# A change to a kernel

A Trainium2 kernel in raw Bass. Each change is traced through the code before it is run; then its result is given, and at the end why.

## The inputs

From the reference program:

~~~python
kernel_name = 'mk_decoder_postln_d1_seqx_r4_85ff9e'
~~~

The reference program's inputs, by name, type and shape:

~~~text
x: float32 [32, 128, 256]
ctx_1024: float32 [32, 128, 256]
L0_attn_W_in: float32 [1024, 256]
L0_attn_W_conv: float32 [512, 1, 4]
L0_attn_b_conv: float32 [512]
L0_attn_W_x: float32 [32, 512]
L0_attn_W_dt: float32 [512, 512]
L0_attn_b_dt: float32 [512]
L0_attn_W_out: float32 [256, 512]
L0_attn_A_log: float32 [512, 16]
L0_attn_D: float32 [512]
L0_xattn_w_q: float32 [256, 256]
L0_xattn_b_q: float32 [256]
L0_xattn_w_k: float32 [256, 256]
L0_xattn_b_k: float32 [256]
L0_xattn_w_v: float32 [256, 256]
L0_xattn_b_v: float32 [256]
L0_xattn_w_o: float32 [256, 256]
L0_xattn_b_o: float32 [256]
L0_ffn_w1: float32 [1024, 256]
L0_ffn_b1: float32 [1024]
L0_ffn_w2: float32 [256, 1024]
L0_ffn_b2: float32 [256]
~~~

## The kernel

This version passes the check below. Parts that the changes do not touch are left out, as marked.

~~~python
import concourse.bass as bass
from concourse import mybir
from contextlib import ExitStack
def decoder_layer(nc, xT_d, x_d, ctxT_d, w_inT_d, w_conv_d, b_conv_d, w_xT_d, w_dtT_d, b_dt_d, w_outT_d,
                  A_log_d, D_d, wq_d, bq_d, wk_d, bk_d, wv_d, bv_d, wo_d, bo_d, w1_d, b1_d, w2_d, b2_d,
                    out_d, x2_d, b_rows_d, wints_d):
    fp32, bf16 = mybir.dt.float32, mybir.dt.bfloat16
    ALU, ACT, AX = mybir.AluOpType, mybir.ActivationFunctionType, mybir.AxisListType
    SEQS, L, DM = x_d.shape
    P = 128
    KM = DM // P
    DI = w_dtT_d.shape[0]
    C = DI // P
    NS = A_log_d.shape[1]
    TAPS = w_conv_d.shape[1]
    B = 4
    TOK = B * L
    TILES = SEQS // B
    H, DH = 16, DM // 16
    HG = 4
    NG = H // HG
    HP = P // DH
    VW = DH + 1
    CT = 32
    FF = w1_d.shape[0]
    FC = FF // P
    PAD = TAPS - 1
    BG = 4
    N_CONSTS_V = 7
    NP = NS // 2
    LN_EPS = 1e-5
    Q_EPS = 1e-8
    BIG = 2.0 ** 60
    MAGIC = 1.5 * 2.0 ** 23
    MASKED = -4.0e9
    ctx = ExitStack()
    with ctx:
        def sb(name, shape, dt=fp32):
            return ctx.enter_context(nc.sbuf_tensor(name, shape, dt))
        def sem(name):
            return ctx.enter_context(nc.semaphore(name))
# ... lines 42 to 44 left out
        w_out = sb("w_out", [P, C, DM])
# ... lines 46 to 50 left out
        A = sb("A", [P, C, NS])
# ... lines 52 to 66 left out
        xres = sb("xres", [P, B, DM])
# ... lines 68 to 70 left out
        xg = sb("xg", [P, 2, C, 2, TOK])
# ... lines 72 to 82 left out
        r1 = xres
# ... lines 84 to 92 left out
        KB = sb("KB", [P, 2, KM, HP, L])
# ... lines 94 to 96 left out
        PT = sb("PT", [P, 2, HG, L])
# ... lines 98 to 146 left out
        bank = [ctx.enter_context(nc.psum_tensor(f"bank{i}", [P, 512], fp32)) for i in range(8)]
# ... lines 148 to 155 left out
        xres_in = sem("xres_in")
# ... lines 157 to 198 left out
        y_done = sem("y_done")
        wout_full = sem("wout_full")
        r1_done = sem("r1_done")
        ln_stats = [sem("ln1_stats"), sem("ln2_stats")]
        ln_mv = [sem("ln1_mv"), sem("ln2_mv")]
# ... lines 204 to 216 left out
        ot_full = sem("ot_full")
        ot_copied = sem("ot_copied")
        oq_full = sem("oq_full")
        rden_done = sem("rden_done")
# ... lines 221 to 258 left out
        class Tile:
            def __init__(self, r, k):
                self.r, self.k = r, k
                self.t = 2 * r + k
                self.half = r + k // 2
                self.slot = k % 2
            def next(self):
                return Tile(self.r, self.k + 1)
            def prev(self):
                return Tile(self.r, self.k - 1)
        def counted(eng, count):
            eng.reg_add(count, count, 1)
            return eng.snap(count)
        FIRST, LAST = Tile(0, 0), Tile(TILES // 2 - 1, 1)
        def main_loop(eng, step):
            step(FIRST, True, False)
            with eng.Fori(0, (TILES - 2) // 2) as r:
                for k in (1, 2):
                    step(Tile(r, k), True, True)
            step(LAST, False, True)
        def ffn_loop(eng, first_product, second_product):
            def chunks(g):
                for f in range(FC):
                    first_product(g, f)
            def sequences(g):
                for b in range(B):
                    second_product(g, b)
            chunks(FIRST)
            with eng.Fori(0, (TILES - 2) // 2) as r:
                for k in range(2):
                    chunks(Tile(r, k + 1))
                    sequences(Tile(r, k))
            chunks(LAST)
            sequences(LAST.prev())
            sequences(LAST)
        SLOTS = C * NS
        LEAD = 2
        FRONT_AT = (0, 11, 24, 33)
        FRONT_PIECES = 9
        KV_AT = {2: 0, 18: 1, 42: 2, 44: 3}
        DT_AT = (51, 3, 19, 35)
        DT_PIECES = 6
        B_AT = 46
        ATT_AT = (3, 14, 26, 37)
        ATT_PIECES = 27
        def front_pieces(p):
            return [(chunk, p - at) for chunk, at in enumerate(FRONT_AT) if 0 <= p - at < FRONT_PIECES]
        def dt_piece(p):
            for chunk, at in enumerate(DT_AT):
                if 0 <= p - at < DT_PIECES:
                    return chunk, p - at, chunk == 0
            return None
        def att_pieces(p):
            return [(b, p - at) for b, at in enumerate(ATT_AT) if 0 <= p - at < ATT_PIECES]
        def chunk_before(t, c):
            return (t, c - 1) if c else (t.prev(), C - 1)
        def ahead(t, p, has_next):
            c, n = divmod(p + LEAD, NS)
            if c < C:
                return t, c, n
            return (t.next(), 0, n) if has_next else None
        def rows(dram):
            return dram.rearrange("(k p) n -> p k n", p=P)
        WEIGHTS = [(w1raw, rows(w1_d)), (w2raw, rows(w2_d)), (w_in[:, :, :], rows(w_inT_d)),
                   (w_dt[:, :, :], rows(w_dtT_d)), (w_out[:, :, :], rows(w_outT_d)),
                   (w_xb[:, :, :], rows(w_xT_d)[:, :, NS:2 * NS]),
                   (cw[:, :, :], rows(w_conv_d)), (A[:, :, :], rows(A_log_d))]
        WEIGHTS += [(w_att[:, i, :, :], rows(w)) for i, w in enumerate((wq_d, wk_d, wv_d, wo_d))]
        WEIGHTS += [(dst[:, :], src) for dst, src in
                    ((cb, b_conv_d), (bdt, b_dt_d), (Dc, D_d), (bq, bq_d), (bk, bk_d), (b1, b1_d))]
        WEIGHTS += [(dst[:, :], src.partition_broadcast(P)) for dst, src in ((bv, bv_d), (bo, bo_d))]
        ALL_WEIGHTS = 16 * len(WEIGHTS)
        @block.sync
        def _(sp):
            def load_xT(f):
                sp.dma_start(xT[:, f.slot, :, :], rows(xT_d)[:, :, bass.ds(f.t * TOK, TOK)]).then_inc(xT_in[f.slot], 16)
            def load_ctx(f):
                sp.dma_start(ctxT[:, :, :], rows(ctxT_d)[:, :, bass.ds(f.t * TOK, TOK)]).then_inc(ctx_in, 16)
            def load_xres(f):
                sp.dma_start(xres[:, :, :], x_d.rearrange("s l d -> l s d")[:, bass.ds(f.t * B, B), :])\
                    .then_inc(xres_in, 16)
            def store_b(f):
                sp.wait_ge(b_copied, f.t + 1)
                sp.dma_start(b_rows_d[bass.ds(f.t, 1), :, :].rearrange("a n t -> (a n) t"), b_sb[:, :])\
                    .then_inc(b_stored, 16)
                sp.wait_ge(b_stored, 16 * (f.t + 1))
            def spread_b(f, g, first):
                if not first:
                    sp.wait_ge(u_done, NS * (C * f.t - 1) + BG * (g + 1))
                sp.dma_start(Bb[:, BG * g:BG * g + BG, :],
                             b_rows_d[bass.ds(f.t, 1), BG * g:BG * g + BG, :].rearrange("a n t -> (a n) t")
                             .partition_broadcast(P)).then_inc(b_spread[g], 16)
            def key_blocks(a, b, first=False):
                if b == 0:
                    sp.wait_ge(wq_stored, 16)
                    sp.wait_ge(kv_copied, C * a.t + C)
                    if first:
                        sp.wait_ge(blocks_zero, 1)
                if b >= 2 or not first:
                    sp.wait_ge(s_full, NG * (B * a.t + b - 1))
                for m in range(KM):
                    for h in range(HP):
                        sp.dma_start(KB[DH * h:DH * h + DH, b % 2, m, h, :],
                                     kT[DH * h:DH * h + DH, m, b * L:b * L + L]).then_inc(kb_in[b % 2], 16)
            def store_x2(a, b):
                sp.wait_ge(x2_done, B * a.t + b + 1)
                sp.dma_start(x2_d[bass.ds(B * a.t + b, 1), :, :].rearrange("a l d -> (a l) d"), x2[:, b % 2, :])\
                    .then_inc(x2_stored[b % 2], 16)
# ... lines 367 to 423 left out
            for b in range(2, B):
                store_x2(LAST, b)
            sp.wait_ge(s_full, NG * SEQS)
            sp.dma_start(wq_flat, wints_d).then_inc(wq_back, 16)
            for s in range(2):
                sp.wait_ge(x2_stored[s], 16 * SEQS // 2)
            sp.dma_start(x2all[:, SEQS - B:, :], x2_d.rearrange("s l d -> l s d")[:, SEQS - B:, :])\
                .then_inc(x2_back, 16)
            with sp.Fori(0, TILES // 2) as r:
                for k in range(2):
                    g = Tile(r, k)
                    sp.wait_ge(x3_done, B * g.t + B)
                    sp.dma_start(out_d.rearrange("s l d -> l s d")[:, bass.ds(B * g.t, B), :], x3[k])\
                        .then_inc(out_stored[k], 16)
            for s in range(2):
                sp.wait_ge(out_stored[s], 16 * TILES // 2)
        @block.gpsimd
        def _(pool):
            nc.gpsimd.memset(identf[:, :], 0.0).then_inc(consts, 1)
            nc.gpsimd.memset(mask[:, :, :], 0.0).then_inc(consts, 1)
            pool.wait_ge(consts, 2)
            nc.gpsimd.affine_select(out=identf[:, :], in_=identf[:, :], compare_op=ALU.not_equal, fill=1.0,
                                    base=0, pattern=[[-1, P]], channel_multiplier=1).then_inc(consts, 1)
            nc.gpsimd.affine_select(out=mask[:, :, :], in_=mask[:, :, :], compare_op=ALU.is_ge, fill=MASKED,
                                    base=0, pattern=[[0, HG], [-1, L]], channel_multiplier=1).then_inc(consts, 1)
            pool.wait_ge(consts, 4)
            nc.gpsimd.tensor_copy(identb[:, :], identf[:, :]).then_inc(consts, 1)
            def silu(f, chunk, has_prev):
                pool.wait_ge(sg_done, C * f.t + chunk + 1)
                if chunk == 0 and has_prev:
                    pool.wait_ge(wout_full, 2 * (f.t - 1))
                nc.gpsimd.tensor_tensor(xg[:, f.slot, chunk, :, :], zz[:, :, :], sg[:, :, :], ALU.mult)\
                    .then_inc(xg_done, 1)
            def dt_x(t, c):
                pool.wait_ge(dt_done, C * t.t + c + 1)
                nc.gpsimd.tensor_tensor(v[:, c % 2, :], dt[:, c % 2, :], xg[:, t.slot, c, 0, :], ALU.mult)\
                    .then_inc(v_done, 1)
            def drive(t, c, n, first=False):
                s = NS * (C * t.t + c) + n
                if n == 0:
                    pool.wait_ge(v_done, C * t.t + c + 1)
                if c == 0 and n % BG == 0:
                    pool.wait_ge(b_spread[n // BG], 16 * (t.t + 1))
                if not (first and c == 0 and n < 4):
                    pool.wait_ge(scan_done, s - 3)
                nc.gpsimd.tensor_tensor(u[:, n % 4, :], v[:, c % 2, :], Bb[:, n, :], ALU.mult).then_inc(u_done, 1)
            def x1_bias(a, b):
                pool.wait_ge(x1_done, B * a.t + b + 1)
                nc.gpsimd.tensor_tensor(x1b[:, b % 2, :], x1[:, :], bo[:, :], ALU.add).then_inc(x1b_done, 1)
            def step(t, has_next, has_prev):
                for p in range(SLOTS):
                    at = ahead(t, p, has_next)
                    if at:
                        drive(*at, first=not has_prev and at[0] is t)
                    if has_prev:
                        for b, piece in att_pieces(p):
                            if piece == 5:
                                x1_bias(t.prev(), b)
                    if has_next:
                        for chunk, piece in front_pieces(p):
                            if piece == 8:
                                silu(t.next(), chunk, has_prev)
                    at = dt_piece(p)
                    if at and at[1] == 5 and (has_next or not at[2]):
                        dt_x(t.next() if at[2] else t, at[0])
            pool.wait_ge(wq_copied, 8)
            pool.wait_ge(wq_stored, 16)
            nc.gpsimd.memset(KB[:, :, :, :, :], 0.0).then_inc(blocks_zero, 1)
            for c in range(C):
                silu(FIRST, c, False)
            dt_x(FIRST, 0)
            for n in range(LEAD):
                drive(FIRST, 0, n, first=True)
            main_loop(pool, step)
            for b in range(B):
                x1_bias(LAST, b)
            pool.wait_ge(run_max, TILES)
            nc.gpsimd.partition_all_reduce(g1, mxs[:, B:B + 1], P, bass.bass_isa.ReduceOp.max).then_inc(g1_done, 1)
            pool.wait_ge(hmax_done, 1)
            nc.gpsimd.partition_all_reduce(g2, hmax, P, bass.bass_isa.ReduceOp.max).then_inc(g2_done, 1)
            pool.wait_ge(b2q_done, 1)
            pool.wait_ge(x2_back, 16 * TILES)
            with pool.Fori(0, TILES) as g:
                pool.wait_ge(r3_done, B * g)
                nc.gpsimd.tensor_tensor(x2b, x2all[:, bass.ds(B * g, B), :],
                                        b2q.unsqueeze(1).to_broadcast([P, B, DM]), ALU.add).then_inc(x2b_done, 1)
        @block.scalar
        def _(act):
# ... lines 512 to 514 left out
            for i in range(8):
                act.wait_ge(wq_full, i + 1)
                src = bank[4 + i % 4][:, 0:KM * P].bitcast(bf16)
                if i < 4:
                    nc.scalar.copy(w1q[:, :, 2 * i * P:(2 * i + 2) * P], src.rearrange("p (k f) -> p k f", k=KM))\
                        .then_inc(wq_copied, 1)
                else:
                    nc.scalar.copy(w2q[:, 2 * (i - 4):2 * (i - 4) + 2, :], src.rearrange("p (f o) -> p f o", f=2))\
                        .then_inc(wq_copied, 1)
# ... lines 524 to 542 left out
            def b_copy(f):
                act.wait_ge(bp_full, f.t + 1)
                act.wait_ge(b_stored, 16 * f.t)
                nc.scalar.copy(b_sb[:, :], fb[0:NS, :]).then_inc(b_copied, 1)
            def dt_stage(t, c, piece, has_prev):
                j = C * t.t + c
                if piece == 1:
                    act.wait_ge(dtp_full, j + 1)
                    act.wait_ge(dt_done, j)
                    if c or has_prev:
                        act.wait_ge(y_done, j - 1)
                    nc.scalar.activation(e2[:, :], fb[:, :], ACT.Exp, bias=bdt[:, c:c + 1]).then_inc(dt_exp, 1)
                if piece == 3:
                    act.wait_ge(dt_cut, j + 1)
                    nc.scalar.activation(e2[:, :], e2[:, :], ACT.Ln, bias=1.0).then_inc(dt_ln, 1)
            def keys(t, m, has_prev):
                act.wait_ge(kv_full, C * t.t + KM + m + 1)
                if has_prev and m == 0:
                    for s in range(2):
                        act.wait_ge(kb_in[s], 16 * H * (B // 2) * t.t)
                nc.scalar.activation(kT[:, m, :], fb[:, :], ACT.Identity, bias=bk[:, m:m + 1])\
                    .then_inc(kv_copied, 1)
            def decay(t, c, n, first=False):
                s = NS * (C * t.t + c) + n
                if n == 0:
                    act.wait_ge(dt_done, C * t.t + c + 1)
                if not (first and c == 0 and n < 4):
                    act.wait_ge(scan_done, s - 3)
                nc.scalar.activation(dA[:, n % 4, :].rearrange("p (b l) -> p b l", b=B)[:, :, 1:],
                                     dt[:, c % 2, :].rearrange("p (b l) -> p b l", b=B)[:, :, 1:],
                                     ACT.Exp, scale=A[:, c, n:n + 1]).then_inc(dA_done, 1)
            def norm(which, i):
                act.wait_ge(ln_mv[which], i + 1)
                nc.scalar.activation(lv[which][:, :], mv[which][:, 1:2], ACT.Ln, bias=eps[:, :])\
                    .then_inc(ln_lv[which], 1)
                act.wait_ge(ln_lv[which], i + 1)
                nc.scalar.activation(rs[which][:, :], lv[which][:, :], ACT.Exp, scale=-0.5).then_inc(ln_rs[which], 1)
            def exps(i, g):
                act.wait_ge(max_done, NG * i + g + 1)
                for h in range(HG):
                    nc.scalar.activation(Pr[:, g % 2, h, :], sbank[g % 2][:, h * L:h * L + L], ACT.Exp,
                                         bias=nmax[:, g % 2, h:h + 1]).then_inc(exp_done, 1)
            def pt_copy(i, g):
                act.wait_ge(pt_full, NG * i + g + 1)
                nc.scalar.copy(PT[:, g % 2, :, :], pb[:, :].rearrange("p (h l) -> p h l", h=HG)).then_inc(pt_copied, 1)
            def ot_copy(i, g):
                act.wait_ge(ot_full, NG * i + g + 1)
                nc.scalar.copy(OTs[:, g, :], ob[:, 0:L]).then_inc(ot_copied, 1)
            def attention(a, b, n):
                i = B * a.t + b
                if n == 3:
                    norm(0, i)
                if n == 6:
                    act.wait_ge(x1T_full, i + 1)
                    nc.scalar.copy(x1T[:, :, :], pb[:, 0:KM * L].rearrange("p (k l) -> p k l", k=KM))\
                        .then_inc(x1T_copied, 1)
                if n == 8:
                    act.wait_ge(q_full, i + 1)
                    for m in range(KM):
                        nc.scalar.activation(qT[:, m, :], ob[:, m * L:m * L + L], ACT.Identity,
                                             bias=bq[:, m:m + 1], scale=float(DH) ** -0.5).then_inc(q_copied, 1)
                if 15 <= n < 15 + NG:
                    ot_copy(i, n - 15)
                if 13 <= n < 13 + NG:
                    pt_copy(i, n - 13)
                if 11 <= n < 11 + NG:
                    exps(i, n - 11)
                if n == 22:
                    act.wait_ge(ont_full, i + 1)
                    nc.scalar.copy(OnT, ab[:, 0:KM * L].rearrange("p (k l) -> p k l", k=KM))\
                        .then_inc(ont_copied, 1)
                if n == 25:
                    norm(1, i)
# ... lines 616 to 646 left out
            def xq_copy(g):
                act.wait_ge(xqt_full, g + 1)
                nc.scalar.copy(xqT[:, :, g * TOK:g * TOK + TOK],
                               bank[4 + g % 2][:, :].bitcast(bf16).rearrange("p (k t) -> p k t", k=KM))\
                    .then_inc(xqt_copied, 1)
# ... lines 652 to 662 left out
            def relu_h(g, f):
                i = FC * g.t + f
                act.wait_ge(h_full, i + 1)
                if f >= 2 or g is not FIRST:
                    act.wait_ge(hq_done, i - 1)
                nc.scalar.activation(hr[:, f % 2, :], bank[f % 4][:, :], ACT.Relu, bias=b1h[:, f:f + 1],
                                     scale=sc1h[:, f:f + 1]).then_inc(h_relu, 1)
            def norm3(g, b):
                i = B * g.t + b
                act.wait_ge(f_mv, i + 1)
                nc.scalar.activation(lv3[:, b:b + 1], mv3[:, 2 * b + 1:2 * b + 2], ACT.Ln, bias=eps[:, :])\
                    .then_inc(f_lv, 1)
                act.wait_ge(f_lv, i + 1)
                nc.scalar.activation(rs3[:, b:b + 1], lv3[:, b:b + 1], ACT.Exp, scale=-0.5).then_inc(f_rs, 1)
            ffn_loop(act, relu_h, norm3)
        @block.vector
        def _(dve):
# ... lines 680 to 684 left out
            def link(ins):
                links[0] += 1
                ins.then_inc(f_link, 1)
                dve.wait_ge(f_link, links[0])
            steps = [0]
            def wstep(ins):
                steps[0] += 1
                ins.then_inc(wq_step, 1)
                dve.wait_ge(wq_step, steps[0])
# ... lines 694 to 702 left out
            for raw, ints, steps_, recip, n_out, wide in ((w1raw, w1i, sw1, rw1, FC, DM), (w2raw, w2i, sw2, rw2, KM, FF)):
# ... lines 704 to 706 left out
                for o in range(n_out):
                    wstep(nc.vector.tensor_scalar(raw[:, o, :], raw[:, o, :], recip[:, o:o + 1], MAGIC, ALU.mult, ALU.add))
                wstep(nc.vector.tensor_scalar(raw, raw, MAGIC - 128.0, MAGIC + 127.0, ALU.max, ALU.min))
                wstep(nc.vector.tensor_scalar(ints, raw, MAGIC, None, ALU.subtract))
            def front(f, chunk, piece):
                j = C * f.t + chunk
                if 1 <= piece <= TAPS:
                    tap = TAPS - piece
                    if piece == 1:
                        dve.wait_ge(x_copied, j + 1)
                        dve.wait_ge(xg_done, j)
                    else:
                        dve.wait_ge(conv_step, TAPS * j + piece - 1)
                    acc = zz[:, 0, :].rearrange("p (b l) -> p b l", b=B)
                    src = pad[:, :, tap:tap + L]
                    if piece == 1:
                        ins = nc.vector.tensor_scalar(acc, src, cw[:, chunk, tap:tap + 1], cb[:, chunk:chunk + 1],
                                                      ALU.mult, ALU.add)
                    else:
                        ins = nc.vector.scalar_tensor_tensor(acc, src, cw[:, chunk, tap:tap + 1], acc,
                                                             ALU.mult, ALU.add)
                    ins.then_inc(conv_step, 1)
                if piece == 6:
                    dve.wait_ge(sg_exp, j + 1)
                    nc.vector.tensor_scalar(sg[:, :, :], sg[:, :, :], BIG, 0.0, ALU.min, ALU.max).then_inc(sg_cut, 1)
            def dt_stage(t, c, piece, has_prev):
                j = C * t.t + c
                if piece == 2:
                    dve.wait_ge(dt_exp, j + 1)
                    nc.vector.tensor_scalar(e2[:, :], e2[:, :], BIG, 0.0, ALU.min, ALU.max).then_inc(dt_cut, 1)
                if piece == 4:
                    dve.wait_ge(dt_ln, j + 1)
                    if has_prev or c >= 2:
                        dve.wait_ge(dA_done, NS * (j - 1))
                        dve.wait_ge(v_done, j - 1)
                    nc.vector.scalar_tensor_tensor(dt[:, c % 2, :], fb[:, :], bdt[:, c:c + 1], e2[:, :],
                                                   ALU.add, ALU.max).then_inc(dt_done, 1)
            def values(t, pair, has_prev):
                dve.wait_ge(kv_full, C * t.t + pair + 1)
                for i in range(2):
                    ins = nc.vector.tensor_tensor(Va[:, t.slot, 2 * pair + i, :, 0:DH],
                                                  fb[:, i * DM:i * DM + DM].rearrange("p (h d) -> p h d", h=H),
                                                  bv[:, :].rearrange("p (h d) -> p h d", h=H), ALU.add)
                ins.then_inc(kv_copied, 1)
            def scan(t, c, n, has_prev):
                s = NS * (C * t.t + c) + n
                if n % 2 and (has_prev or c or n > 1):
                    dve.wait_ge(pair_done, NP * (C * t.t + c) + n // 2)
                dve.wait_ge(dA_done, s + 1)
                dve.wait_ge(u_done, s + 1)
                dst = hodd[:, :] if n % 2 else he[:, n // 2 % 2, :]
                nc.vector.tensor_tensor_scan(dst, dA[:, n % 4, :], u[:, n % 4, :], 0.0, ALU.mult, ALU.add)\
                    .then_inc(scan_done, 1)
            def add_pair(t, c, k, has_prev):
                q = NP * (C * t.t + c) + k
                dve.wait_ge(scan_done, 2 * q + 2)
                if has_prev or c or k >= 4:
                    dve.wait_ge(sum_done, q - 3)
                nc.vector.tensor_tensor(hs[:, k % 4, :], hodd[:, :], he[:, k % 2, :], ALU.add).then_inc(pair_done, 1)
            def gate(t, c):
                j = C * t.t + c
                dve.wait_ge(sum_done, NP * j + NP)
                nc.vector.scalar_tensor_tensor(y1[:, :], xg[:, t.slot, c, 0, :], Dc[:, c:c + 1], ysum[:, :],
                                               ALU.mult, ALU.add).then_inc(y1_done, 1)
                dve.wait_ge(y1_done, j + 1)
                nc.vector.tensor_tensor(xg[:, t.slot, c, 1, :], y1[:, :], xg[:, t.slot, c, 1, :], ALU.mult)\
                    .then_inc(y_done, 1)
            def residual1(a, pair):
                dve.wait_ge(wout_full, 2 * a.t + pair + 1)
                if pair == 0:
                    dve.wait_ge(xres_in, 16 * (a.t + 1))
                nc.vector.tensor_tensor(r1[:, 2 * pair:2 * pair + 2, :],
                                        bank[pair][:, :].rearrange("p (s d) -> p s d", s=2),
                                        xres[:, 2 * pair:2 * pair + 2, :], ALU.add).then_inc(r1_done, 1)
            def norm(which, row):
                nc.vector.bn_stats(st[which][:, :], row).then_inc(ln_stats[which], 1)
                value = counted(dve, norms[which])
                dve.wait_ge(consts_v, N_CONSTS_V)
                dve.wait_ge(ln_stats[which], value)
                nc.vector.bn_aggr(mv[which][:, :], st[which][:, :]).then_inc(ln_mv[which], 1)
            def normed(which, i, dst, row, done):
                dve.wait_ge(ln_rs[which], i + 1)
                nc.vector.tensor_scalar(dst, row, mv[which][:, 0:1], rs[which][:, :], ALU.subtract, ALU.mult)\
                    .then_inc(done, 1)
            def attention(a, b, n):
                i = B * a.t + b
                if n in (1, 2) and b == 0:
                    residual1(a, n - 1)
                if n == 2:
                    if b == 0:
                        dve.wait_ge(r1_done, 2 * a.t + 2)
                    norm(0, r1[:, b, :])
                if n == 4:
                    if b:
                        dve.wait_ge(x1b_done, i)
                    normed(0, i, x1[:, :], r1[:, b, :], x1_done)
                if 10 <= n < 10 + NG:
                    g = n - 10
                    dve.wait_ge(s_full, NG * i + g + 1)
                    nc.vector.tensor_reduce(nmax[:, g % 2, :], sbank[g % 2][:, :].rearrange("p (h l) -> p h l", h=HG),
                                            AX.X, ALU.max, negate=True).then_inc(max_done, 1)
                if n == 20:
                    dve.wait_ge(oq_full, i + 1)
                    heads = ab[:, :].rearrange("p (h w) -> p h w", h=H)
                    nc.vector.reciprocal(rden[:, :].unsqueeze(2), heads[:, :, DH:DH + 1]).then_inc(rden_done, 1)
                    dve.wait_ge(rden_done, i + 1)
                    nc.vector.tensor_tensor(On.rearrange("p (h d) -> p h d", h=H), heads[:, :, 0:DH],
                                            rden[:, :].unsqueeze(2).to_broadcast([P, H, DH]), ALU.mult)\
                        .then_inc(on_done, 1)
                if n == 24:
                    dve.wait_ge(wo_full, i + 1)
                    dve.wait_ge(x1b_done, i + 1)
                    nc.vector.tensor_tensor(r2[:, b % 2, :], ab[:, 0:DM], x1b[:, b % 2, :], ALU.add).then_inc(r2_done, 1)
                    dve.wait_ge(r2_done, i + 1)
                    norm(1, r2[:, b % 2, :])
                if n == 26:
                    if b >= 2:
                        dve.wait_ge(x2_stored[b % 2], 16 * (2 * a.t + b // 2))
                    else:
                        dve.wait_ge(x2_stored[b % 2], 16 * (2 * a.t))
                    normed(1, i, x2[:, b % 2, :], r2[:, b % 2, :], x2_done)
                    dve.wait_ge(x2_done, i + 1)
                    nc.vector.tensor_reduce(mxs[:, b:b + 1], x2[:, b % 2, :], AX.X, ALU.max).then_inc(mx_done, 1)
                    if b == B - 1:
                        dve.wait_ge(mx_done, i + 1)
                        nc.vector.tensor_reduce(mxs[:, B:B + 1], mxs[:, :], AX.X, ALU.max).then_inc(run_max, 1)
            def step(t, has_next, has_prev):
                for p in range(SLOTS):
                    c, n = divmod(p, NS)
                    scan(t, c, n, has_prev)
                    if n % 2 == 0 and n:
                        add_pair(t, c, n // 2 - 1, has_prev)
                    if n == 0 and (c or has_prev):
                        add_pair(*chunk_before(t, c), NP - 1, True)
                    if n == 2 and (c or has_prev):
                        gate(*chunk_before(t, c))
                    if has_prev:
                        for b, piece in att_pieces(p):
                            attention(t.prev(), b, piece)
                    if p in KV_AT and KV_AT[p] < 2:
                        values(t, KV_AT[p], has_prev)
                    if has_next:
                        for chunk, piece in front_pieces(p):
                            front(t.next(), chunk, piece)
                    at = dt_piece(p)
                    if at and (has_next or not at[2]):
                        dt_stage(t.next() if at[2] else t, *at[:2], has_prev or at[2])
            for c in range(C):
                for piece in (1, 2, 3, 4, 6):
# ... lines 856 to 869 left out
            link(nc.vector.tensor_tensor(t8, b1[:, :], r8, ALU.mult))
            link(nc.vector.tensor_scalar(t8, t8, MAGIC, MAGIC, ALU.add, ALU.subtract))
            link(nc.vector.tensor_tensor(b1q, t8, sc1, ALU.mult))
            nc.vector.memset(onesf, 1.0).then_inc(sw2d_done, 1)
# ... lines 874 to 876 left out
            for g in range(TILES):
                dve.wait_ge(xr_relu, g + 1)
                nc.vector.tensor_scalar(xr, xr, 255.0, MAGIC, ALU.min, ALU.add).then_inc(xr_rnd, 1)
                if g:
                    dve.wait_ge(xqt_full, g)
                dve.wait_ge(xr_rnd, g + 1)
                nc.vector.tensor_scalar(xq, xr, MAGIC, None, ALU.subtract).then_inc(xq_done, 1)
            with dve.Fori(0, TILES) as g:
                for f in range(FC):
                    dve.wait_ge(hm_full, FC * g + f + 1)
                    nc.vector.tensor_reduce(hm[:, f, bass.ds(g, 1)], bank[f % 4][:, :], AX.X, ALU.max)\
                        .then_inc(hm_done, 1)
            dve.wait_ge(hm_done, FC * TILES)
            link(nc.vector.tensor_reduce(hx, hm, AX.X, ALU.max))
            link(nc.vector.tensor_tensor(hx, hx, sc1, ALU.mult))
            link(nc.vector.tensor_tensor(hx, hx, b1q, ALU.add))
            link(nc.vector.tensor_reduce(hmax, hx, AX.X, ALU.max))
            nc.vector.tensor_scalar(hmax, hmax, 0.0, None, ALU.max).then_inc(hmax_done, 1)
# ... lines 895 to 900 left out
            dve.wait_ge(sw2_full, 1)
            link(nc.vector.tensor_scalar(sc2, bank[5][:, 0:DM], s2, None, ALU.mult))
            link(nc.vector.reciprocal(r256, sc2))
            link(nc.vector.tensor_tensor(t256, b2, r256, ALU.mult))
            link(nc.vector.tensor_scalar(t256, t256, MAGIC, MAGIC, ALU.add, ALU.subtract))
            nc.vector.tensor_tensor(b2q, t256, sc2, ALU.mult).then_inc(b2q_done, 1)
            def round_h(g, f):
                i = FC * g.t + f
                if f == 0 and g is not FIRST:
                    dve.wait_ge(o_full, B * (g.t - 1))
                dve.wait_ge(h_relu, i + 1)
                nc.vector.tensor_scalar(hr[:, f % 2, :], hr[:, f % 2, :], 255.0, MAGIC, ALU.min, ALU.add)\
                    .then_inc(h_rnd, 1)
                dve.wait_ge(h_rnd, i + 1)
                nc.vector.tensor_scalar(hq[:, g.slot, f, :], hr[:, f % 2, :], MAGIC, None, ALU.subtract)\
                    .then_inc(hq_done, 1)
            def output(g, b):
# ... lines 918 to 921 left out
                dve.wait_ge(o_full, i + 1)
                nc.vector.tensor_tensor(r3[:, b, :], bank[6 + b % 2][:, 0:DM], sc2, ALU.mult).then_inc(o_scaled, 1)
                dve.wait_ge(o_scaled, i + 1)
                nc.vector.tensor_tensor(r3[:, b, :], r3[:, b, :], x2b[:, b, :], ALU.add).then_inc(r3_done, 1)
                dve.wait_ge(r3_done, i + 1)
                nc.vector.bn_stats(st3[:, 6 * b:6 * b + 6], r3[:, b, :]).then_inc(f_stats, 1)
# ... lines 928 to 931 left out
            def rows_out(g, b):
                i = B * g.t + b
                dve.wait_ge(f_rs, i + 1)
                nc.vector.tensor_scalar(x3[g.slot][:, b, :], r3[:, b, :], mv3[:, 2 * b:2 * b + 1], rs3[:, b:b + 1],
                                        ALU.subtract, ALU.mult).then_inc(x3_done, 1)
            def output_step(g, b):
                output(g, b)
                if b:
                    rows_out(g, b - 1)
                if b == B - 1:
                    rows_out(g, b)
                    dve.wait_ge(out_stored[1 - g.slot], 16 * (g.prev().half + 1))
            ffn_loop(dve, round_h, output_step)
        @block.tensor
        def _(pe):
            mm = nc.tensor.matmul
            pe.wait_ge(consts, 5)
            pe.wait_ge(consts_v, N_CONSTS_V)
            pe.wait_ge(weights, ALL_WEIGHTS)
            pe.wait_ge(wq_step, 2 * 5 + FC + KM)
            for i in range(8):
                if i >= 4:
                    pe.wait_ge(wq_copied, i - 3)
                dst = bank[4 + i % 4][:, 0:KM * P].bitcast(bf16)
                for k in range(KM):
                    for f in range(2):
                        if i < 4:
                            ins = nc.tensor.transpose(dst[:, (2 * k + f) * P:(2 * k + f + 1) * P],
                                                      w1i[:, 2 * i + f, k * P:k * P + P], identb[:, :])
                        else:
                            c = 2 * (i - 4) + f
                            ins = nc.tensor.transpose(dst[:, (2 * f + k) * P:(2 * f + k + 1) * P],
# ... lines 964 to 966 left out
            def x_half(f, chunk):
                if chunk == 0:
                    pe.wait_ge(xT_in[f.slot], 16 * (f.half + 1))
                for k in range(KM):
                    ins = mm(fb[:, :], w_in[:, k, chunk * P:chunk * P + P], xT[:, f.slot, k, :],
                             start=k == 0, stop=k == KM - 1)
                ins.then_inc(xp_full, 1)
            def res_half(f, chunk):
                pe.wait_ge(x_copied, C * f.t + chunk + 1)
                for k in range(KM):
                    ins = mm(fb[:, :], w_in[:, k, DI + chunk * P:DI + chunk * P + P], xT[:, f.slot, k, :],
                             start=k == 0, stop=k == KM - 1)
                ins.then_inc(rp_full, 1)
            def keys_values(t, i):
                if i == 0:
                    pe.wait_ge(ctx_in, 16 * (t.t + 1))
                if i < 2:
                    for s in range(2):
                        b = 2 * i + s
                        for k in range(KM):
                            ins = mm(fb[:, s * DM:s * DM + DM], ctxT[:, k, b * L:b * L + L], w_att[:, 2, k, :],
                                     start=k == 0, stop=k == KM - 1)
                else:
                    m = i - 2
                    for k in range(KM):
                        ins = mm(fb[:, :], w_att[:, 1, k, m * P:m * P + P], ctxT[:, k, :],
                                 start=k == 0, stop=k == KM - 1)
                ins.then_inc(kv_full, 1)
            def b_proj(f):
                pe.wait_ge(xg_done, C * f.t + C)
                for k in range(C):
                    ins = mm(fb[0:NS, :], w_xb[:, k, :], xg[:, f.slot, k, 0, :], start=k == 0, stop=k == C - 1)
                ins.then_inc(bp_full, 1)
            def dt_proj(t, c):
                for k in range(C):
                    ins = mm(fb[:, :], w_dt[:, k, c * P:c * P + P], xg[:, t.slot, k, 0, :],
                             start=k == 0, stop=k == C - 1)
                ins.then_inc(dtp_full, 1)
            def add_states(t, c, k, has_prev):
                q = NP * (C * t.t + c) + k
                pe.wait_ge(pair_done, q + 1)
                if k == 0 and (has_prev or c):
                    pe.wait_ge(y1_done, C * t.t + c)
                mm(ysum[:, :], identf[:, :], hs[:, k % 4, :], start=k == 0, stop=k == NP - 1).then_inc(sum_done, 1)
            def out_proj(a, pair):
                if pair == 0:
                    pe.wait_ge(y_done, C * a.t + C)
                    pe.wait_ge(pt_copied, NG * B * a.t)
                else:
                    pe.wait_ge(ot_copied, NG * B * a.t)
                for s in range(2):
                    b = 2 * pair + s
                    for k in range(C):
                        ins = mm(bank[pair][:, s * DM:s * DM + DM], xg[:, a.slot, k, 1, b * L:b * L + L],
                                 w_out[:, k, :], start=k == 0, stop=k == C - 1)
                ins.then_inc(wout_full, 1)
            def scores(b, i, half_i, g):
                if g == 0:
                    pe.wait_ge(q_copied, KM * i + KM)
                    pe.wait_ge(kb_in[b % 2], 16 * H * half_i)
                if g >= 2:
                    pe.wait_ge(exp_done, HG * (NG * i + g - 1))
                m, half = g // 2, g % 2
                mm(sbank[g % 2][:, :], qT[:, m, :], KB[:, b % 2, m, HG * half:HG * half + HG, :], start=True, stop=False)
                mm(sbank[g % 2][:, :], identb[:, :], mask[:, :, :], start=False, stop=True).then_inc(s_full, 1)
            def transpose_exps(i, g):
                pe.wait_ge(exp_done, HG * (NG * i + g + 1))
                if g:
                    pe.wait_ge(pt_copied, NG * i + g)
                for h in range(HG):
                    ins = nc.tensor.transpose(pb[:, h * L:h * L + L], Pr[:, g % 2, h, :], identf[:, :])
                ins.then_inc(pt_full, 1)
            def weigh_values(a, b, i, g):
                pe.wait_ge(pt_copied, NG * i + g + 1)
                if g:
                    pe.wait_ge(ot_copied, NG * i + g)
                for h in range(HG):
                    ins = mm(ob[CT * h:CT * h + VW, 0:L], Va[:, a.slot, b, HG * g + h, :], PT[:, g % 2, h, :],
                             start=True, stop=True)
                ins.then_inc(ot_full, 1)
            def attention(a, b, n):
                i = B * a.t + b
                if n == 0 and b == 0:
                    for pair in range(2):
                        out_proj(a, pair)
                if n == 5:
                    pe.wait_ge(x1_done, i + 1)
                    if b == 0:
                        pe.wait_ge(r1_done, 2 * a.t + 2)
                    else:
                        pe.wait_ge(pt_copied, NG * i)
                    for k in range(KM):
                        ins = nc.tensor.transpose(pb[:, k * L:k * L + L], x1[:, k * P:k * P + P], identf[:, :])
                    ins.then_inc(x1T_full, 1)
                if n == 7:
                    pe.wait_ge(x1T_copied, i + 1)
                    if b:
                        pe.wait_ge(ot_copied, NG * i)
                    for m in range(KM):
                        for k in range(KM):
                            ins = mm(ob[:, m * L:m * L + L], w_att[:, 0, k, m * P:m * P + P], x1T[:, k, :],
                                     start=k == 0, stop=k == KM - 1)
                    ins.then_inc(q_full, 1)
                if 14 <= n < 14 + NG:
                    weigh_values(a, b, i, n - 14)
                if 12 <= n < 12 + NG:
                    transpose_exps(i, n - 12)
                if 9 <= n < 9 + NG:
                    scores(b, i, 2 * a.t + b // 2 + 1, n - 9)
                if n == 19:
                    pe.wait_ge(ot_copied, NG * i + NG)
                    pe.wait_ge(r2_done, i)
                    for g in range(NG):
                        ins = nc.tensor.transpose(ab[:, g * L:g * L + L], OTs[:, g, :], identf[:, :])
                    ins.then_inc(oq_full, 1)
                if n == 21:
                    pe.wait_ge(on_done, i + 1)
                    for k in range(KM):
                        ins = nc.tensor.transpose(ab[:, k * L:k * L + L], On[:, k * P:k * P + P], identf[:, :])
                    ins.then_inc(ont_full, 1)
                if n == 23:
                    pe.wait_ge(ont_copied, i + 1)
                    for k in range(KM):
                        ins = mm(ab[:, 0:DM], OnT[:, k, :], w_att[:, 3, k, :], start=k == 0, stop=k == KM - 1)
                    ins.then_inc(wo_full, 1)
            def front_bank_free(t, p, has_next):
                used = []
                if has_next:
                    used += [(at + k, ("x", "res")[k], chunk) for chunk, at in enumerate(FRONT_AT) for k in range(2)]
                    used += [(B_AT, "B", 0), (DT_AT[0], "dt", 0)]
                used += [(at, "kv", i) for at, i in KV_AT.items()]
                used += [(DT_AT[c], "dt", c) for c in range(1, C)]
                before = sorted(x for x in used if x[0] < p)
                if not before:
# ... lines 1101 to 1103 left out
                if kind == "x":
                    pe.wait_ge(x_copied, C * t.next().t + i + 1)
                elif kind == "res":
                    pe.wait_ge(res_copied, C * t.next().t + i + 1)
                elif kind == "kv":
                    pe.wait_ge(kv_copied, C * t.t + i + 1)
                elif kind == "B":
                    pe.wait_ge(b_copied, t.t + 2)
                else:
                    pe.wait_ge(dt_done, C * t.t + i + 1)
            def step(t, has_next, has_prev):
                for p in range(SLOTS):
                    c, n = divmod(p, NS)
                    if n % 2 and n > 1:
                        add_states(t, c, n // 2 - 1, has_prev)
                    if n == 1 and (c or has_prev):
                        add_states(*chunk_before(t, c), NP - 1, True)
                    if has_prev:
                        for b, piece in att_pieces(p):
                            attention(t.prev(), b, piece)
                    if has_next:
                        for chunk, piece in front_pieces(p):
# ... lines 1126 to 1128 left out
                            if piece == 1:
                                res_half(t.next(), chunk)
                    if p in KV_AT:
                        front_bank_free(t, p, has_next)
                        keys_values(t, KV_AT[p])
                    if p == B_AT and has_next:
                        front_bank_free(t, p, has_next)
                        b_proj(t.next())
                    at = dt_piece(p)
                    if at and at[1] == 0 and (has_next or not at[2]):
                        front_bank_free(t, p, has_next)
                        dt_proj(t.next() if at[2] else t, at[0])
            for c in range(C):
                if c:
# ... lines 1143 to 1155 left out
            for g in range(TILES):
                pe.wait_ge(xq_done, g + 1)
                if g >= 2:
                    pe.wait_ge(xqt_copied, g - 1)
                dst = bank[4 + g % 2][:, :].bitcast(bf16).rearrange("p (k t) -> p k t", k=KM)
                for b in range(B):
                    for k in range(KM):
# ... lines 1163 to 1165 left out
            pe.wait_ge(xqt_copied, TILES)
            mm(bank[5][:, 0:DM], onesf, sw2d, start=True, stop=True).then_inc(sw2_full, 1)
            def products(dst, g, f, full):
                for k in range(KM):
                    ins = mm(dst[:, :], w1q[:, k, f * P:f * P + P], xqT[:, k, bass.ds(g * TOK, TOK)],
                             start=k == 0, stop=k == KM - 1)
                ins.then_inc(full, 1)
            def tile_max(g, first):
                for f in range(FC):
                    if not (first and f < 4):
                        pe.wait_ge(hm_done, FC * g + f - 3)
                    products(bank[f % 4], g, f, hm_full)
# ... lines 1178 to 1182 left out
            def first_products(g, f):
                if f >= 4 or g is not FIRST:
                    pe.wait_ge(h_relu, FC * g.t + f - 3)
                products(bank[f % 4], g.t, f, h_full)
            def second_products(g, b):
                if b == 0:
                    pe.wait_ge(hq_done, FC * g.t + FC)
                if b >= 2:
                    pe.wait_ge(o_scaled, B * g.t + b - 1)
                else:
                    pe.wait_ge(o_scaled, B * g.t)
                for f in range(FC):
                    ins = mm(bank[6 + b % 2][:, 0:DM], hq[:, g.slot, f, b * L:b * L + L], w2q[:, f, :],
                             start=f == 0, stop=f == FC - 1)
                ins.then_inc(o_full, 1)
            ffn_loop(pe, first_products, second_products)
def kernel(x, ctx_1024, L0_attn_W_in, L0_attn_W_conv, L0_attn_b_conv, L0_attn_W_x, L0_attn_W_dt, L0_attn_b_dt,
# ... lines 1200 to 1206 left out
    S, L, D = x.shape
    def cols(a):
        return np.asarray(a).reshape(-1, 128).T
# ... lines 1210 to 1220 left out
    for name, a in by_name.items():
        a = np.ascontiguousarray(a)
        arrays["in_" + name] = a
        args.append(nc.dram_tensor("in_" + name, a.shape, _mybir.dt.from_np(a.dtype), kind="ExternalInput").ap())
    f32 = _mybir.dt.float32
    args.append(nc.dram_tensor("out", (S, L, D), f32, kind="ExternalOutput").ap())
    args.append(nc.dram_tensor("x2_rows", (S, L, D), f32, kind="Internal").ap())
    args.append(nc.dram_tensor("b_rows", (S // 4, 16, 4 * L), f32, kind="Internal").ap())
    args.append(nc.dram_tensor("wq_int", (128, 4096), _mybir.dt.bfloat16, kind="Internal").ap())
# ... lines 1230 to 1233 left out
~~~

## The check

Each version is built for the chip and then run in the instruction-level simulator with its race detector on. The run must end, and the outputs must be finite and agree with the reference within bounds. A version can fail by a data race, a semaphore race, a deadlock, NaN or inf, wrong values, a read of memory that it has not written, or a refusal by the build. The simulator fills memory that was never written with NaN and refuses most reads of bytes that still belong to an earlier tile.

## Change 1, to the kernel above

~~~diff
--- before.py
+++ after.py
@@ -293,12 +293,12 @@
             sequences(LAST)
         SLOTS = C * NS
         LEAD = 2
-        FRONT_AT = (0, 11, 24, 33)
+        FRONT_AT = (0, 12, 24, 32)
         FRONT_PIECES = 9
-        KV_AT = {2: 0, 18: 1, 42: 2, 44: 3}
-        DT_AT = (51, 3, 19, 35)
+        KV_AT = {2: 0, 18: 1, 44: 2, 46: 3}
+        DT_AT = (51, 7, 19, 34)
         DT_PIECES = 6
-        B_AT = 46
+        B_AT = 42
         ATT_AT = (3, 14, 26, 37)
         ATT_PIECES = 27
         def front_pieces(p):
@@ -451,7 +451,7 @@
             def silu(f, chunk, has_prev):
                 pool.wait_ge(sg_done, C * f.t + chunk + 1)
                 if chunk == 0 and has_prev:
-                    pool.wait_ge(wout_full, 2 * (f.t - 1))
+                    pool.wait_ge(wout_full, B * (f.t - 1))
                 nc.gpsimd.tensor_tensor(xg[:, f.slot, chunk, :, :], zz[:, :, :], sg[:, :, :], ALU.mult)\
                     .then_inc(xg_done, 1)
             def dt_x(t, c):
@@ -771,13 +771,12 @@
                 dve.wait_ge(y1_done, j + 1)
                 nc.vector.tensor_tensor(xg[:, t.slot, c, 1, :], y1[:, :], xg[:, t.slot, c, 1, :], ALU.mult)\
                     .then_inc(y_done, 1)
-            def residual1(a, pair):
-                dve.wait_ge(wout_full, 2 * a.t + pair + 1)
-                if pair == 0:
+            def residual1(a, b):
+                dve.wait_ge(wout_full, B * a.t + b + 1)
+                if b == 0:
                     dve.wait_ge(xres_in, 16 * (a.t + 1))
-                nc.vector.tensor_tensor(r1[:, 2 * pair:2 * pair + 2, :],
-                                        bank[pair][:, :].rearrange("p (s d) -> p s d", s=2),
-                                        xres[:, 2 * pair:2 * pair + 2, :], ALU.add).then_inc(r1_done, 1)
+                nc.vector.tensor_tensor(r1[:, b, :], bank[b // 2][:, b % 2 * DM:b % 2 * DM + DM], xres[:, b, :],
+                                        ALU.add).then_inc(r1_done, 1)
             def norm(which, row):
                 nc.vector.bn_stats(st[which][:, :], row).then_inc(ln_stats[which], 1)
                 value = counted(dve, norms[which])
@@ -790,11 +789,11 @@
                     .then_inc(done, 1)
             def attention(a, b, n):
                 i = B * a.t + b
-                if n in (1, 2) and b == 0:
+                if 1 <= n <= B and b == 0:
                     residual1(a, n - 1)
                 if n == 2:
                     if b == 0:
-                        dve.wait_ge(r1_done, 2 * a.t + 2)
+                        dve.wait_ge(r1_done, B * a.t + 2)
                     norm(0, r1[:, b, :])
                 if n == 4:
                     if b:
@@ -1008,17 +1007,15 @@
                 if k == 0 and (has_prev or c):
                     pe.wait_ge(y1_done, C * t.t + c)
                 mm(ysum[:, :], identf[:, :], hs[:, k % 4, :], start=k == 0, stop=k == NP - 1).then_inc(sum_done, 1)
-            def out_proj(a, pair):
-                if pair == 0:
+            def out_proj(a, b):
+                if b == 0:
                     pe.wait_ge(y_done, C * a.t + C)
                     pe.wait_ge(pt_copied, NG * B * a.t)
-                else:
+                if b == 2:
                     pe.wait_ge(ot_copied, NG * B * a.t)
-                for s in range(2):
-                    b = 2 * pair + s
-                    for k in range(C):
-                        ins = mm(bank[pair][:, s * DM:s * DM + DM], xg[:, a.slot, k, 1, b * L:b * L + L],
-                                 w_out[:, k, :], start=k == 0, stop=k == C - 1)
+                for k in range(C):
+                    ins = mm(bank[b // 2][:, b % 2 * DM:b % 2 * DM + DM], xg[:, a.slot, k, 1, b * L:b * L + L],
+                             w_out[:, k, :], start=k == 0, stop=k == C - 1)
                 ins.then_inc(wout_full, 1)
             def scores(b, i, half_i, g):
                 if g == 0:
@@ -1046,13 +1043,12 @@
                 ins.then_inc(ot_full, 1)
             def attention(a, b, n):
                 i = B * a.t + b
-                if n == 0 and b == 0:
-                    for pair in range(2):
-                        out_proj(a, pair)
+                if n < B and b == 0:
+                    out_proj(a, n)
                 if n == 5:
                     pe.wait_ge(x1_done, i + 1)
                     if b == 0:
-                        pe.wait_ge(r1_done, 2 * a.t + 2)
+                        pe.wait_ge(r1_done, B * a.t + 2)
                     else:
                         pe.wait_ge(pt_copied, NG * i)
                     for k in range(KM):
@@ -1062,6 +1058,8 @@
                     pe.wait_ge(x1T_copied, i + 1)
                     if b:
                         pe.wait_ge(ot_copied, NG * i)
+                    else:
+                        pe.wait_ge(r1_done, B * a.t + B)
                     for m in range(KM):
                         for k in range(KM):
                             ins = mm(ob[:, m * L:m * L + L], w_att[:, 0, k, m * P:m * P + P], x1T[:, k, :],
~~~

### Trace

1. Hunks in order.
   - Slot tables: `FRONT_AT`, `KV_AT`, `DT_AT`, `B_AT` move users of bank `fb`, plus `zz`, `sg`, `e2`, `dt`.
   - `silu`: the wait on `wout_full` goes from 2 to B counts per tile.
   - `residual1`: one call per sequence, reading `bank[b // 2]` one half at a time and writing `r1[:, b, :]`; `r1_done` now counts 4 per tile.
   - DVE `attention`: the calls spread over n = 1..4, with the wait on `r1_done` at `B * a.t + 2`.
   - `out_proj`: one call per sequence, writing `bank[b // 2]` one half at a time; `wout_full` counts 4 per tile.
   - PE `attention`: `out_proj` at n = 0..3, `r1_done` waits at n = 5 and, new, at n = 7.

2. Sizes. The old view `bank[pair][:, :].rearrange("p (s d) -> p s d", s=2)` on 512 columns gives DM = 256. KM = 2, DH = 16, L = 128 (from `x1[:, k * P:...]` transposed with `identf` and TOK = 512), NS = 16, and C = 4 from the four chunk starts, so SLOTS = 64. Bank half b%2 is columns 0:256 or 256:512, 1 KiB each. Sequences 0 and 1 share bank 0; 2 and 3 share bank 1.

3. Slot tables, uses of `fb` in a middle tile: x/res at 0, 1; kv0 at 2; dt1 at 7; x/res at 12, 13; kv1 at 18; dt2 at 19; x/res at 24, 25; x/res at 32, 33; dt3 at 34; B at 42; kv2 at 44; kv3 at 46; dt0 at 51. No two coincide. `front_bank_free` sorts this list and waits for the copy of an earlier use; its selection line is left out. dt1 ends in DVE piece 4 at p = 11, before PE needs the bank at 12. B needs `xg_done` of chunk 3, whose silu is at 32+8 = 40, before 42. No cycle appears in this list.

4. Is every dt ready for its chunk? `decay`/`drive` run LEAD = 2 ahead, so chunk 1 starts at p = 14, 2 at 30, 3 at 46, next 0 at 62. `dt_x` runs at 7+5 = 12, 24, 39 and 56. Each is issued on Pool before its `v_done` wait.

5. Does `e2`'s guard still fit? ACT piece 1 waits `y_done >= j - 1`. For c = 3 that is 4t+2, the gate of chunk 1 at DVE p = 34, and the ACT piece is at 35. DVE does not wait for this dt before piece 2 at p = 36. For c = 1, `y_done >= 4t` comes from the gate at p = 2. Both can be met. Chunk 2's front piece 8 and chunk 3's piece 0 now share p = 32; DVE piece 1 at p = 33 still waits `xg_done >= j`. ACT's copies in the front are left out.

6. `silu` count. For f = t+1 the slot of `xg` was last used by tile t-1. Its products finish at `wout_full` = 4(t-1)+4 = 4t, and the wait is B*(f.t-1) = 4t. PE issues the last at p = 6 and Pool waits at p = 8. With t = 1 it is 4, tile 0's four products. Exact.

7. `residual1` counts. DVE for sequence b waits 4a+b+1, which is `out_proj(a, b)`'s increment on the single PE queue, where matmuls complete in order. `xres_in` is waited at b = 0, before all four. `r1` is `xres`, updated in place over identical elements.

8. Do norms of sequences 2 and 3 read `r1` before it lands? The old DVE wait for 2a+2 covered all rows; the new one covers rows 0 and 1 only. The Trainium skill's page on VectorE warns that DRAIN does not make a same-engine read-after-write safe. Following the semaphores: PE at n = 7, b = 0 waits `r1_done >= B * a.t + B`, then `q_full`, ACT `q_copied`, PE `scores`, `s_full`; DVE waits that at n = 10, p = 13. The norm of sequence 2 is at p = 28. The chain orders it.

9. Does the x1 transpose at n = 5 overwrite bank 0 too soon? `pt_copied` guards `pb` against the first `out_proj`, so `pb` appears to be bank 0, and `ob`, guarded by `ot_copied`, bank 1. Count 4a+2 means both bank 0 reads are complete; count 4a+4, before `ob` is written at n = 7, covers bank 1. DVE issues the four reads at p = 4..7, and PE's wait for 4a+4 is at p = 10, so no deadlock.

10. Are the reads ordered against the other half's writes? For tile a = 0, t = 1: PE at p = 3 issues `out_proj(a, 0)` into bank 0, columns 0:256, and sets `wout_full` to 1. At p = 4 it issues `out_proj(a, 1)`, four matmuls into bank 0, columns 256:512. The new code has `if b == 0:` and `if b == 2:` waits only; b = 1 waits on nothing. At p = 4, n is even so `add_states` is not called; front piece 4 uses no PE product, and no KV, B or dt entry is at 3 or 4 (the tables hold 2 and 7).

11. On the other side DVE at p = 4 runs `residual1(a, 0)`: `dve.wait_ge(wout_full, 1)`, then reads `bank[0][:, 0:256]` on 128 partitions. The count 1 is reached by the first product alone, so the read may start while PE writes columns 256:512 of the same bank. PE has no wait on `r1_done` until n = 5. Nothing orders the two.

12. Do disjoint columns save it? The Trainium skill's PSUM page says a collision goes by bank × quadrant, disjoint columns included, and that TensorE write against VectorE read raises `PSUM_COLLISION` with wrong read data possible. Both accesses span all four quadrants. The old code waited for the whole pair's product before reading its bank, while PE had moved to the other bank; that separation is gone. The has_written side is harmless: group b = 0 is closed when b = 1's `start` clears the bits, and only bits are cleared.

13. The same holds for bank 1: `out_proj(a, 3)` writes columns 256:512 at p = 6 without a wait, and `residual1(a, 2)` waits only for 4a+3 and reads columns 0:256. This repeats for every tile.

14. Whether the left-out lines of the sync queue hold other consumers of `r1_done` or `wout_full` cannot be checked; a stale multiplier there would be a further ordering fault.

15. Weighing: schedule constants, counts and the norm chain close. The unordered PE write and DVE read inside one PSUM bank stand from the first tile processed by attention, on printed lines alone. The values would otherwise be right, since the columns are disjoint. The remaining doubt is whether the detector judges by bank rather than by bytes. The forecast is a race reported as a PSUM bank conflict between `out_proj(a, 1)` and `residual1(a, 0)`.

Verdict before the run: it fails with a data race (chance of passing: 12 in 100).

### Result

The version failed with a data race.

~~~text
PsumBankConflict: PSUM bank conflict (core 0): DVE READ(bank0) and the earlier PE WRITE(bank0) both use PSUM bank 0, partitions 0-31, and nothing orders them: the earlier instruction is PE instruction #153 and engine DVE is only synchronized with PE instructions through #149.
Prior Instruction I-8436 :  PE Matmult out=[dt.float32@bank0_set+256:[[512, 128], [1, 256]]] in=[dt.float32@w_out_set+768:[[1024, 128], [1, 256]], dt.float32@xg_set+3712:[[8192, 128], [1, 128]]] start_tensor_calc=False stop_tensor_calc=True tile_size=(128, 128) tile_position=(0, 0)  update:S[wout_full]++1
Current Instruction I-4868 : DVE TensorTensor wait:S[xres_in]>=R[DVE_tmp_4865] out=[dt.float32@xres_set:[[1024, 128], [1, 256]]] in=[dt.float32@bank0_set:[[512, 128], [1, 256]], dt.float32@xres_set:[[1024, 128], [1, 256]]] op=AluOpType.add  update:S[r1_done]++1
~~~

## Trying a fix

Step 11 found this, with steps 10 and 12. PE #153 is the fourth matmul of `out_proj(0, 1)`, writing bank 0 from column 256; PE #149 ends `out_proj(0, 0)`. The DVE read is `residual1(0, 0)`, synchronized only through #149. Its wait must count both products of the bank.

~~~diff
--- before.py
+++ after.py
@@ -773,5 +773,5 @@
                     .then_inc(y_done, 1)
             def residual1(a, b):
-                dve.wait_ge(wout_full, B * a.t + b + 1)
+                dve.wait_ge(wout_full, B * a.t + b // 2 * 2 + 2)
                 if b == 0:
                     dve.wait_ge(xres_in, 16 * (a.t + 1))
~~~

Sequences 0 and 1 now wait for two products, 2 and 3 for four, so each bank's writes end before its reads. PE issues products 2 and 4 at n = 1 and n = 3, where DVE first waits for them, and neither product waits on `r1_done`: no deadlock. Bank 1 is mended by the same line. The left-out front copies and sync counts, with the moved slot tables, remain the risk. Chance of passing: 85 in 100.

The patched version passed the check.

The pass confirms that the two raised counts, 2 for sequence 0 and 4 for sequence 2, are met without deadlock. It does not test them separately; the patched version was not run on a chip. This is a cure: sequences 1 and 3 keep their counts, and the products stay split over n = 0..3. Given up is the overlap of a bank's first read with the product into its other half.

## Why change 1 failed

The deciding rule is that two engines' accesses conflict by bank × quadrant, disjoint columns included. It comes from the Trainium skill's PSUM page, and the message applies the same rule.

Before the change `wout_full` rose only once both halves of a bank were written, so that count alone kept the read apart from the other half's product.

By that page a chip could be harmed too: a TensorE write and a VectorE read that meet there at the same time raise `PSUM_COLLISION`, and the read can return wrong data.

The trace in hindsight. The forecast before the change was run was right. Steps 10 to 12 decided it, and they hold.

The failing run settles the doubt in step 15 about whether the detector judges by bank or by bytes: it judges by bank. The bank 1 case of step 13 was not reported; the same repair line removes it.

Step 9 inferred where `pb` and `ob` lie from their guards. Steps 3, 5 and 14 touched left-out lines; the patched version keeps the new slot tables and the `silu` count, which bears out steps 3 to 6 on the simulator only.

To carry over. When a completion count for PSUM results is split into finer pieces, check whether TensorE's next piece lands in a bank and 32-partition quadrant that the newly released VectorE or ScalarE access is using. Disjoint columns do not separate them.
